# First full version of the audio-tower block in raw Bass: strided depthwise conv, L1-distance attention over eight groups of two batches, and a top-2 mixture of six experts, on five hand-synchronised engines

A Trainium2 kernel in raw Bass, reviewed for correctness before it was run.

## The reference

~~~python
import numpy as np
import jax
import jax.numpy as jnp
def _softmax(x, axis=-1):
    return jax.nn.softmax(x, axis=axis)
def _gelu(x):
    return jax.nn.gelu(x, approximate=True)
def _silu(x):
    return jax.nn.silu(x)
def _sigmoid(x):
    return jax.nn.sigmoid(x)
def _layernorm(x, axis=-1, eps=1e-05):
    m = jnp.mean(x, axis=axis, keepdims=True)
    v = jnp.var(x, axis=axis, keepdims=True)
    return (x - m) / jnp.sqrt(v + eps)
def _scatter_add(tgt, idx, src, axis=0):
    return tgt.at[idx].add(src)
def _segment_sum(src, seg, n):
    return jax.ops.segment_sum(src, seg, n)
kernel_name = 'mk_audio_tower_d1_tok_audfeat256_r4_7dd29d'
def setup_inputs(seed: int=0):
    np.random.seed(seed)
    _w = jnp.asarray
    def _rec_inputs():
        import jax
        import jax.numpy as jnp
        _rk = jax.random.key(seed)
        x = -5.07413e-05 + 0.999912 * jax.random.normal(jax.random.fold_in(_rk, 1), (16, 256, 64), jnp.float32)
        return x
    x = _rec_inputs()
    def _L0_tok_setup():
        import jax, jax.numpy as jnp
        from jax import lax
        import numpy as np
        B, T, C, K, STRIDE = (16, 4000, 64, 5, 2)
        EPS = 0.001
        key = jax.random.key(seed)
        k0, k1, k2, k3 = jax.random.split(key, 4)
        x = jax.random.normal(k0, (B, T, C), dtype=jnp.float32)
        w = jax.random.normal(k1, (K, 1, C), dtype=jnp.float32) * 0.1
        b = jax.random.normal(k2, (C,), dtype=jnp.float32) * 0.01
        gamma = jnp.ones((C,), dtype=jnp.float32)
        beta = jnp.zeros((C,), dtype=jnp.float32)
        alpha = jnp.full((C,), 0.25, dtype=jnp.float32) + 0.01 * jax.random.normal(k3, (C,), dtype=jnp.float32)
        return {'x': x, 'w': w, 'b': b, 'gamma': gamma, 'beta': beta, 'alpha': alpha}
    _L0_tok_all = _L0_tok_setup()
    _L0_tok_in = {k: v for k, v in _L0_tok_all.items() if k in ('w', 'b', 'gamma', 'beta', 'alpha')}
    del _L0_tok_all
    def _L0_attn_setup():
        import jax, jax.numpy as jnp
        import numpy as np
        D_MODEL = 64
        N_HEAD = 8
        def _l1_scores(q, k):
            scale = 1.0 / np.sqrt(q.shape[-1]).astype(np.float32)
            q_sbhw = q.transpose(1, 0, 2, 3)
            def one_query(qs):
                return -jnp.sum(jnp.abs(qs[:, None, :, :] - k), axis=-1) * scale
            s = jax.lax.map(one_query, q_sbhw)
            return s.transpose(1, 0, 2, 3)
        key = jax.random.key(seed)
        ks = jax.random.split(key, 3)
        b, t = (4, 250)
        x = jax.random.normal(ks[0], (b, t, D_MODEL), jnp.float32)
        wqv_w = 0.005 * jax.random.normal(ks[1], (3 * N_HEAD * D_MODEL, D_MODEL), jnp.float32)
        wqv_b = jnp.zeros((3 * N_HEAD * D_MODEL,), jnp.float32)
        wk = 0.005 * jnp.ones((N_HEAD, D_MODEL), jnp.float32)
        fanin_w = 0.005 * jax.random.normal(ks[2], (D_MODEL, D_MODEL), jnp.float32)
        fanin_b = jnp.zeros((D_MODEL,), jnp.float32)
        return dict(x=x, wqv_w=wqv_w, wqv_b=wqv_b, wk=wk, fanin_w=fanin_w, fanin_b=fanin_b)
    _L0_attn_all = _L0_attn_setup()
    _L0_attn_in = {k: v for k, v in _L0_attn_all.items() if k in ('wqv_w', 'wqv_b', 'wk', 'fanin_w', 'fanin_b')}
    del _L0_attn_all
    def _L0_ffn_setup():
        import jax, jax.numpy as jnp
        import numpy as np
        E, D, H, TOP_K = (6, 64, 64, 2)
        ROUTER_H = D // 2
        key = jax.random.key(seed)
        ks = jax.random.split(key, 12)
        s = 1.0 / np.sqrt(D)
        sh = 1.0 / np.sqrt(H)
        sr = 1.0 / np.sqrt(ROUTER_H)
        return {'features': jax.random.normal(ks[0], (8, 1024, D), dtype=jnp.float32), 'router_w1': jax.random.uniform(ks[1], (D, ROUTER_H), jnp.float32, -s, s), 'router_b1': jnp.zeros((ROUTER_H,), jnp.float32), 'router_w2': jax.random.uniform(ks[2], (ROUTER_H, E), jnp.float32, -sr, sr), 'router_b2': jnp.zeros((E,), jnp.float32), 'expert_w1': jax.random.uniform(ks[3], (E, D, H), jnp.float32, -s, s), 'expert_b1': jnp.zeros((E, H), jnp.float32), 'expert_w2': jax.random.uniform(ks[4], (E, H, H), jnp.float32, -sh, sh), 'expert_b2': jnp.zeros((E, H), jnp.float32), 'expert_w3': jax.random.uniform(ks[5], (E, H, D), jnp.float32, -sh, sh), 'expert_b3': jnp.zeros((E, D), jnp.float32)}
    _L0_ffn_all = _L0_ffn_setup()
    _L0_ffn_in = {k: v for k, v in _L0_ffn_all.items() if k in ('router_w1', 'router_b1', 'router_w2', 'router_b2', 'expert_w1', 'expert_b1', 'expert_w2', 'expert_b2', 'expert_w3', 'expert_b3')}
    del _L0_ffn_all
    return {'x': x, 'L0_tok_w': _L0_tok_in['w'], 'L0_tok_b': _L0_tok_in['b'], 'L0_tok_gamma': _L0_tok_in['gamma'], 'L0_tok_beta': _L0_tok_in['beta'], 'L0_tok_alpha': _L0_tok_in['alpha'], 'L0_attn_wqv_w': _L0_attn_in['wqv_w'], 'L0_attn_wqv_b': _L0_attn_in['wqv_b'], 'L0_attn_wk': _L0_attn_in['wk'], 'L0_attn_fanin_w': _L0_attn_in['fanin_w'], 'L0_attn_fanin_b': _L0_attn_in['fanin_b'], 'L0_ffn_router_w1': _L0_ffn_in['router_w1'], 'L0_ffn_router_b1': _L0_ffn_in['router_b1'], 'L0_ffn_router_w2': _L0_ffn_in['router_w2'], 'L0_ffn_router_b2': _L0_ffn_in['router_b2'], 'L0_ffn_expert_w1': _L0_ffn_in['expert_w1'], 'L0_ffn_expert_b1': _L0_ffn_in['expert_b1'], 'L0_ffn_expert_w2': _L0_ffn_in['expert_w2'], 'L0_ffn_expert_b2': _L0_ffn_in['expert_b2'], 'L0_ffn_expert_w3': _L0_ffn_in['expert_w3'], 'L0_ffn_expert_b3': _L0_ffn_in['expert_b3']}
def reference(x, L0_tok_w, L0_tok_b, L0_tok_gamma, L0_tok_beta, L0_tok_alpha, L0_attn_wqv_w, L0_attn_wqv_b, L0_attn_wk, L0_attn_fanin_w, L0_attn_fanin_b, L0_ffn_router_w1, L0_ffn_router_b1, L0_ffn_router_w2, L0_ffn_router_b2, L0_ffn_expert_w1, L0_ffn_expert_b1, L0_ffn_expert_w2, L0_ffn_expert_b2, L0_ffn_expert_w3, L0_ffn_expert_b3):
    import jax
    import jax.numpy as jnp
    def _L0_tok_ref(x, w, b, gamma, beta, alpha):
        import jax, jax.numpy as jnp
        from jax import lax
        import numpy as np
        B, T, C, K, STRIDE = (16, 4000, 64, 5, 2)
        EPS = 0.001
        y = lax.conv_general_dilated(x, w, window_strides=(STRIDE,), padding='SAME', dimension_numbers=('NWC', 'WIO', 'NWC'), feature_group_count=C) + b
        mean = jnp.mean(y, axis=(1, 2), keepdims=True)
        var = jnp.var(y, axis=(1, 2), keepdims=True)
        yn = (y - mean) * lax.rsqrt(var + EPS) * gamma + beta
        return jnp.where(yn > 0, yn, alpha * yn)
    def _L0_attn_ref(x, wqv_w, wqv_b, wk, fanin_w, fanin_b):
        import jax, jax.numpy as jnp
        import numpy as np
        D_MODEL = 64
        N_HEAD = 8
        def _l1_scores(q, k):
            scale = 1.0 / np.sqrt(q.shape[-1]).astype(np.float32)
            q_sbhw = q.transpose(1, 0, 2, 3)
            def one_query(qs):
                return -jnp.sum(jnp.abs(qs[:, None, :, :] - k), axis=-1) * scale
            s = jax.lax.map(one_query, q_sbhw)
            return s.transpose(1, 0, 2, 3)
        b, t, d = x.shape
        h = N_HEAD
        v = (x @ wqv_w.T + wqv_b).reshape(b, t, 3 * h, d)
        q, vf, vb = (v[:, :, :h], v[:, :, h:2 * h], v[:, :, 2 * h:])
        k = x[:, :, None, :] * wk[None, None]
        a = _l1_scores(q, k)
        a = jnp.concatenate([a, jnp.zeros((b, 1, t, h), a.dtype)], axis=1)
        a = jax.nn.softmax(a, axis=1)[:, :t]
        bf = jnp.einsum('bsdh,bshw->bdhw', a, vf)
        bb = jnp.einsum('bdsh,bshw->bdhw', a, vb)
        o = (bf + bb).sum(axis=2).reshape(b, t, d)
        y = o * jax.nn.sigmoid(1.702 * o)
        y = y @ fanin_w.T + fanin_b
        return x + y
    def _L0_ffn_ref(features, router_w1, router_b1, router_w2, router_b2, expert_w1, expert_b1, expert_w2, expert_b2, expert_w3, expert_b3):
        import jax, jax.numpy as jnp
        import numpy as np
        E, D, H, TOP_K = (6, 64, 64, 2)
        ROUTER_H = D // 2
        rh = jax.nn.relu(features @ router_w1 + router_b1)
        expert_logits = jax.nn.softmax(rh @ router_w2 + router_b2, axis=-1)
        top_w, top_i = jax.lax.top_k(expert_logits, TOP_K)
        routing_weights = jax.nn.softmax(top_w, axis=-1)
        h1 = jax.nn.relu(jnp.einsum('bsd,edh->bseh', features, expert_w1) + expert_b1)
        h2 = jax.nn.relu(jnp.einsum('bseh,ehf->bsef', h1, expert_w2) + expert_b2)
        expert_out = jnp.einsum('bsef,efo->bseo', h2, expert_w3) + expert_b3
        sel = jnp.take_along_axis(expert_out, top_i[:, :, :, None], axis=2)
        combined = jnp.sum(sel * routing_weights[..., None], axis=2)
        return combined
    h = _L0_tok_ref(x, L0_tok_w, L0_tok_b, L0_tok_gamma, L0_tok_beta, L0_tok_alpha)
    h = h + _L0_attn_ref(_layernorm(h, axis=-1), L0_attn_wqv_w, L0_attn_wqv_b, L0_attn_wk, L0_attn_fanin_w, L0_attn_fanin_b)
    h = h + _L0_ffn_ref(_layernorm(h, axis=-1), L0_ffn_router_w1, L0_ffn_router_b1, L0_ffn_router_w2, L0_ffn_router_b2, L0_ffn_expert_w1, L0_ffn_expert_b1, L0_ffn_expert_w2, L0_ffn_expert_b2, L0_ffn_expert_w3, L0_ffn_expert_b3)
    return h
_drawn_inputs = setup_inputs
def setup_inputs(seed=0):
    import zlib
    import numpy as np
    out = dict(_drawn_inputs(seed))
    spreads = {'L0_tok_gamma': (1.0, 0.2),
     'L0_tok_beta': (0.0, 0.1),
     'L0_attn_wqv_b': (0.0, 0.8),
     'L0_attn_wk': (0.004999999888241291, 0.6),
     'L0_attn_fanin_b': (0.0, 0.1),
     'L0_ffn_router_b1': (0.0, 0.329),
     'L0_ffn_router_b2': (0.0, 0.1),
     'L0_ffn_expert_b1': (0.0, 0.8),
     'L0_ffn_expert_b2': (0.0, 0.472),
     'L0_ffn_expert_b3': (0.0, 0.1)}
    factors = {'L0_tok_alpha': 3.797, 'L0_attn_wqv_w': 8.0, 'L0_attn_fanin_w': 8.0}
    for name, (base, spread) in spreads.items():
        noise = np.random.default_rng([zlib.crc32(name.encode()), seed]).standard_normal(out[name].shape)
        drawn = base * np.exp(spread * noise) if base else spread * noise
        out[name] = jnp.asarray(drawn.astype(out[name].dtype))
    for name, factor in factors.items():
        out[name] = (out[name] * factor).astype(out[name].dtype)
    return out
~~~

## The kernel

A first version; none has passed the check yet.

The kernel computes the whole block in one launch with T on the partitions. It rewrites |q - x*wk| as |wk| times (2*relu(q/wk - x) - (q/wk - x)). VectorE and ScalarE make the relu pieces, TensorE sums them over channels with a sliding one-hot window into PSUM, and the linear terms enter as a starting matmul and as the bias of Exp. Groups run in register loops with double-buffered D and window, and the next group's q is projected while the current softmax finishes. The expert layers run two experts at a time, the second layer through block-diagonal weights, in a three-stage pipeline.

~~~python
from contextlib import ExitStack
import concourse.bass as bass
from concourse import mybir
F32 = mybir.dt.float32
ALU = mybir.AluOpType
ACT = mybir.ActivationFunctionType
AX = mybir.AxisListType
NB, T_IN, C = 16, 256, 64
TAPS = 5
T = T_IN // 2
NH = 8
P = 128
BG = 2
NG = NB // BG
GC = BG * T
TQ = 4
NJ = 32 // 2
HEADS_PER_BANK = 512 // GC
NE, RH = 6, 32
NP = NE // 2
TINY = 1e-30
CONV_EPS, LN_EPS = 1e-3, 1e-5
CHUNK_B = 4
COLS = {}
_at = 0
for _name, _n in [("ident", P), ("wq", 4 * 2 * C), ("wv", NH * C), ("wk", NH), ("bq", NH), ("fan", P),
                  ("w1", NE * C), ("w2", NP * P), ("w3", NP * C), ("rw1", RH), ("rw2", NE), ("b1", NP),
                  ("b2", NP), ("rb1", 1), ("b3", C), ("pick", NP * P)]:
    COLS[_name] = (_at, _at + _n)
    _at += _n
NCOLS = _at
ROWS = {}
_at = 0
for _name, _n in [("conv_w", TAPS * C), ("conv_b", C), ("gamma", C), ("beta", C), ("alpha", C), ("fan_b", C),
                  ("bv", 2 * NH * C), ("rb2", NE), ("lower", NE * NE)]:
    ROWS[_name] = (_at, _at + _n)
    _at += _n
NROWS = _at
def build(nc, x_pad, cols, rows, out):
    with ExitStack() as ctx:
        def sb(name, shape):
            return ctx.enter_context(nc.sbuf_tensor(name, shape, F32))
        def sem(name):
            return ctx.enter_context(nc.semaphore(name))
        const = sb("const", [P, NCOLS])
        row = sb("row", [P, NROWS])
        x5 = sb("x5", [P, NB, TAPS, C])
        h = sb("h", [P, NB, C])
        base = sb("base", [P, NB, C])
        xn2x = sb("xn2x", [P, NB, 2, C])
        tmp = sb("tmp", [P, NB, C])
        tmp2 = sb("tmp2", [P, NB, C])
        small = sb("small", [P, 8, NB])
        ones = sb("ones", [P, P])
        XT = sb("XT", [P, NB, T])
        x_now = sb("x_now", [P, BG, T])
        x_next = sb("x_next", [P, BG, T])
        neg_x = sb("neg_x", [P, NB, NJ, TQ])
        neg_xw = sb("neg_xw", [P, NB, NH])
        abs_wk = sb("abs_wk", [P, NH])
        sgn_wk = sb("sgn_wk", [P, NH])
        inv_wk = sb("inv_wk", [P, NH])
        wk8 = sb("wk8", [P, NH])
        start_w = sb("start_w", [P, NH, P])
        hot = sb("hot", [P, NH, 62])
        window = sb("window", [P, 2, NH, 32])
        qn = sb("qn", [P, NH, BG, T])
        D = sb("D", [P, 2, TQ, NH * GC])
        V = sb("V", [P, BG, 2, NH * C])
        A = sb("A", [P, NH, BG, T])
        AT = sb("AT", [P, NH, BG, T])
        den = sb("den", [P, NH, BG])
        den1 = sb("den1", [P, NH, BG])
        rden = sb("rden", [P, NH, BG])
        OT = sb("OT", [P, NG, T])
        ps = ctx.enter_context(nc.psum_tensor("ps", [P, 8, 512], F32))
        R = ps[:, 0:4, :].rearrange("p k (h n) -> p (k h) n", n=GC)
        def cst(name):
            a, b = COLS[name]
            return const[:, a:b]
        def rw(name):
            a, b = ROWS[name]
            return row[:, a:b]
        ident = cst("ident")
        wq = cst("wq").rearrange("p (m n) -> p m n", m=4)
        wv = cst("wv")
        Dt = D[:, 0, :, :].rearrange("p g n -> p (g n)")
        Du = D[:, 1, :, :].rearrange("p g n -> p (g n)")
        gate = Dt[:, 0:1024]
        yT = Dt[:, 1024:2048].rearrange("p (g t) -> p g t", g=NG)
        X2T = Dt[:, 2048:3072].rearrange("p (g t) -> p g t", g=NG)
        rhT = Dt[:, 3072:5120].rearrange("p (i g t) -> p i g t", i=2, g=NG)
        cwT = Dt[:, 5120:7168].rearrange("p (i g t) -> p i g t", i=2, g=NG)
        H1 = Du[:, 0:1024].rearrange("p (k n) -> p k n", k=2)
        H2 = Du[:, 1024:2048].rearrange("p (k n) -> p k n", k=2)
        H2c = Du[:, 2048:3072].rearrange("p (k n) -> p k n", k=2)
        result = Du[:, 3072:4096].rearrange("p (b c) -> p b c", b=NB)
        rt = Du[:, 4096:4096 + 8 * 96].rearrange("p (k b e) -> p k b e", k=8, e=NE)
        rank6 = Du[:, 5120:5120 + 2 * 576].rearrange("p (k b e f) -> p k b e f", k=2, b=NB, e=NE)
        const_loaded, rows_loaded = sem("const_loaded"), sem("rows_loaded")
        x_loaded = [sem(f"x_loaded{i}") for i in range(NB // CHUNK_B)]
        dve_step = sem("dve_step")
        pool_step = sem("pool_step")
        wk_ready = sem("wk_ready")
        stat_ready, stat_summed = sem("stat_ready"), sem("stat_summed")
        act_in, act_out = sem("act_in"), sem("act_out")
        xn_ready, xt_psum, xt_ready = sem("xn_ready"), sem("xt_psum"), sem("xt_ready")
        neg_x_ready = sem("neg_x_ready")
        xw_psum, xw_ready = sem("xw_psum"), sem("xw_ready")
        base_ready = sem("base_ready")
        x_copied = sem("x_copied")
        qp_ready = sem("qp_ready")
        q_ready = sem("q_ready")
        vp_ready, v_ready = sem("vp_ready"), sem("v_ready")
        win_ready = sem("win_ready")
        dve_half, act_half = sem("dve_half"), sem("act_half")
        half_free = sem("half_free")
        e_ready = sem("e_ready")
        norm_step = sem("norm_step")
        a_ready = sem("a_ready")
        tp_ready, at_ready = sem("tp_ready"), sem("at_ready")
        o_done, o_saved = sem("o_done"), sem("o_saved")
        y_ready, fan_done = sem("y_ready"), sem("fan_done")
        x2_ready, x2t_psum, x2t_ready = sem("x2_ready"), sem("x2t_psum"), sem("x2t_ready")
        rh_psum, rh_ready, logit_psum = sem("rh_psum"), sem("rh_ready"), sem("logit_psum")
        cw_ready, cwt_psum, cwt_ready = sem("cw_ready"), sem("cwt_psum"), sem("cwt_ready")
        h1_psum, h1_ready = sem("h1_psum"), sem("h1_ready")
        h2_psum, h2_ready = sem("h2_psum"), sem("h2_ready")
        h2c_ready = sem("h2c_ready")
        y_psum, result_ready, stored = sem("y_psum"), sem("result_ready"), sem("stored")
        NHALF = 2 * NJ // 2
        BANKS = 4
        ACT_PIECES = ((0, 1), (2, 1), (3, 1))
        CHUNKS = [(i, g) for g in range(0, NG, CHUNK_B) for i in range(2)]
        UNITS = [(n, p) for n in range(len(CHUNKS)) for p in range(NP)]
        block = ctx.enter_context(nc.Block())
        @block.sync
        def _(sp):
            for k in range(NB // CHUNK_B):
                b = slice(k * CHUNK_B, (k + 1) * CHUNK_B)
                for first, n in ((0, 2), (2, 2), (4, 1)):
                    src = x_pad[b, first:first + T_IN, :].rearrange("b (t r) c -> t b r c", r=2)[:, :, 0:n, :]
                    sp.dma_start(x5[:, b, first:first + n, :], src).then_inc(x_loaded[k], 16)
            for n, (i, g) in enumerate(CHUNKS):
                sp.wait_ge(result_ready, n + 1)
                view = out.rearrange("(g i) t c -> i t g c", i=2)[i, :, g:g + CHUNK_B, :]
                mine = result.rearrange("p (g i) c -> p i g c", i=2)[:, i, g:g + CHUNK_B, :]
                sp.dma_start(view, mine).then_inc(stored, 16)
            sp.wait_ge(stored, 16 * len(CHUNKS))
        @block.gpsimd
        def _(pool):
            steps = [0]
            def step(ins):
                steps[0] += 1
                ins.then_inc(pool_step, 1)
                pool.wait_ge(pool_step, steps[0])
            step(nc.gpsimd.memset(ones[:], 1.0))
            step(nc.gpsimd.memset(hot[:], 0.0))
            pool.wait_ge(wk_ready, 1)
            step(nc.gpsimd.tensor_copy(hot[0:C, :, 30], abs_wk[0:C, :]))
            step(nc.gpsimd.tensor_copy(hot[C:P, :, 31], abs_wk[C:P, :]))
            step(nc.gpsimd.tensor_scalar(start_w[:], abs_wk[:].unsqueeze(2).to_broadcast([P, NH, P]), -0.25, None,
                                         ALU.mult))
            pool.wait_ge(xn_ready, 1)
            step(nc.gpsimd.tensor_tensor(base[:], h[:], xn2x[:, :, 0, :], ALU.add))
            nc.gpsimd.tensor_tensor(base[:], base[:], rw("fan_b").unsqueeze(1).to_broadcast([P, NB, C]),
                                    ALU.add).then_inc(base_ready, 1)
            def group(G, last):
                pool.wait_ge(vp_ready, G * BG + BG)
                flat = XT[:].rearrange("p b t -> p (b t)")
                copy = nc.gpsimd.tensor_copy(x_now[:].rearrange("p b t -> p (b t)"), flat[:, bass.ds(G * GC, GC)])
                if not last:
                    copy = nc.gpsimd.tensor_copy(x_next[:].rearrange("p b t -> p (b t)"),
                                                 flat[:, bass.ds(G * GC + GC, GC)])
                copy.then_inc(x_copied, 1)
                with pool.Fori(0, NJ // 2) as J:
                    for half in range(2):
                        pool.wait_ge(half_free, G * NHALF + J * 2 + (half + 1))
                        nc.gpsimd.tensor_copy(window[:, half, :, :],
                                              hot[:, :, bass.ds(J * -4 + (30 - 2 * half), 32)]).then_inc(win_ready, 1)
            pool.wait_ge(xt_ready, 4)
            with pool.Fori(0, NG - 1) as G:
                group(G, False)
            group(NG - 1, True)
        def relu_piece(engine, G, J, half, g, b):
            dst = D[:, half, g, :].rearrange("p (h b t) -> p h b t", h=NH, b=BG)[:, :, b, :]
            minus_x = neg_x[:].rearrange("p b j g -> p (b j g)")[
                :, bass.ds(G * (BG * NJ * TQ) + J * (2 * TQ) + (b * NJ * TQ + half * TQ + g), 1)]
            if engine is nc.scalar:
                return nc.scalar.activation(dst, qn[:, :, b, :], ACT.Relu, bias=minus_x)
            return nc.vector.tensor_scalar(dst, qn[:, :, b, :], minus_x, 0.0, ALU.add, ALU.max)
        PIECES = [(g, b) for g in range(TQ) for b in range(BG)]
        @block.scalar
        def _(act):
            act.dma_start(const[:], cols).then_inc(const_loaded, 16)
            act.dma_start(row[:], rows.partition_broadcast(P)).then_inc(rows_loaded, 16)
            act.wait_ge(act_in, 1)
            nc.scalar.activation(tmp2[:], tmp[:], ACT.Square).then_inc(act_out, 1)
            act.wait_ge(act_in, 2)
            nc.scalar.activation(small[:, 2, :], small[:, 1, :], ACT.Sqrt).then_inc(act_out, 1)
            act.wait_ge(act_in, 3)
            nc.scalar.activation(tmp2[:], tmp[:], ACT.Relu).then_inc(act_out, 1)
            act.wait_ge(act_in, 4)
            nc.scalar.activation(tmp2[:], tmp[:], ACT.Square).then_inc(act_out, 1)
            act.wait_ge(act_in, 5)
            nc.scalar.activation(small[:, 2, :], small[:, 1, :], ACT.Sqrt).then_inc(act_out, 1)
            for k in range(4):
                act.wait_ge(xt_psum, k + 1)
                nc.scalar.activation(XT[:, 4 * k:4 * k + 4, :],
                                     ps[:, k, :].rearrange("p (b t) -> p b t", b=4), ACT.Copy).then_inc(xt_ready, 1)
            def group(G, last):
                act.wait_ge(q_ready, G * 2 + 2)
                with act.Fori(0, NJ // 2) as J:
                    for half in range(2):
                        act.wait_ge(half_free, G * NHALF + J * 2 + (half + 1))
                        for g, b in ACT_PIECES:
                            piece = relu_piece(nc.scalar, G, J, half, g, b)
                        piece.then_inc(act_half, 1)
                act.wait_ge(half_free, G * NHALF + (NHALF + 2))
                for k in range(BANKS):
                    for hd in range(HEADS_PER_BANK * k, HEADS_PER_BANK * (k + 1)):
                        for b in range(BG):
                            e = nc.scalar.activation(
                                A[:, hd, b, :], R[:, hd, b * T:(b + 1) * T], ACT.Exp, scale=-0.25,
                                bias=neg_xw[:].rearrange("p b h -> p (b h)")[:, bass.ds(G * (BG * NH) + (b * NH + hd), 1)],
                                accum_out=den[:, hd, b:b + 1])
                    e.then_inc(e_ready, 1)
                for k in range(BANKS):
                    act.wait_ge(tp_ready, G * BANKS + (k + 1))
                    nc.scalar.activation(AT[:, 2 * k:2 * k + 2, :, :],
                                         ps[:, 4 + k % 2, :].rearrange("p (h b t) -> p h b t", h=2, b=BG),
                                         ACT.Copy).then_inc(at_ready, 1)
            act.wait_ge(xw_ready, 1)
            act.wait_ge(neg_x_ready, 8)
            with act.Fori(0, NG - 1) as G:
                group(G, False)
            group(NG - 1, True)
            act.wait_ge(o_saved, NG)
            nc.scalar.activation(gate, OT[:].rearrange("p g t -> p (g t)"), ACT.Exp, scale=-1.702).then_inc(act_out, 1)
            act.wait_ge(act_in, 6)
            nc.scalar.activation(tmp2[:], tmp[:], ACT.Square).then_inc(act_out, 1)
            act.wait_ge(act_in, 7)
            nc.scalar.activation(small[:, 2, :], small[:, 1, :], ACT.Sqrt).then_inc(act_out, 1)
            for k in range(2):
                act.wait_ge(x2t_psum, k + 1)
                nc.scalar.activation(X2T[:, 4 * k:4 * k + 4, :],
                                     ps[:, k, :].rearrange("p (g t) -> p g t", g=4), ACT.Copy).then_inc(x2t_ready, 1)
            for n, (i, g) in enumerate(CHUNKS):
                act.wait_ge(rh_psum, n + 1)
                nc.scalar.activation(rhT[0:RH, i, g:g + CHUNK_B, :],
                                     ps[0:RH, 2 + n, :].rearrange("p (g t) -> p g t", g=CHUNK_B),
                                     ACT.Relu, bias=cst("rb1")[0:RH, :]).then_inc(rh_ready, 1)
            act.wait_ge(act_in, 8)
            nc.scalar.activation(rt[:, 1], rt[:, 0], ACT.Exp).then_inc(act_out, 1)
            act.wait_ge(act_in, 9)
            nc.scalar.activation(rt[:, 3], rt[:, 2], ACT.Exp).then_inc(act_out, 1)
            for k in range(4):
                act.wait_ge(cwt_psum, k + 1)
                nc.scalar.activation(cwT[0:NE, :, :, :].rearrange("p i g t -> p (i g t)")[:, 512 * k:512 * k + 512],
                                     ps[0:NE, k, :], ACT.Copy).then_inc(cwt_ready, 1)
            for u, (n, p) in enumerate(UNITS):
                act.wait_ge(h1_psum, u + 1)
                if u >= 2:
                    act.wait_ge(h2_psum, u - 1)
                nc.scalar.activation(H1[:, u % 2, :], ps[:, u % 2, :], ACT.Relu,
                                     bias=cst("b1")[:, p:p + 1]).then_inc(h1_ready, 1)
                act.wait_ge(h2_psum, u + 1)
                if u >= 2:
                    act.wait_ge(h2c_ready, u - 1)
                nc.scalar.activation(H2[:, u % 2, :], ps[:, 2 + u % 2, :], ACT.Relu,
                                     bias=cst("b2")[:, p:p + 1]).then_inc(h2_ready, 1)
        @block.vector
        def _(dve):
            steps = [0]
            def step(ins):
                steps[0] += 1
                ins.then_inc(dve_step, 1)
                dve.wait_ge(dve_step, steps[0])
            def over_c(ap):
                return ap.unsqueeze(2).to_broadcast([P, NB, C])
            def over_b(ap):
                return ap.unsqueeze(1).to_broadcast([P, NB, C])
            dve.wait_ge(const_loaded, 16)
            step(nc.vector.tensor_scalar(inv_wk[:], cst("wk"), -1.0, None, ALU.mult))
            step(nc.vector.tensor_tensor(abs_wk[:], cst("wk"), inv_wk[:], ALU.max))
            step(nc.vector.tensor_scalar(abs_wk[:], abs_wk[:], TINY, None, ALU.max))
            step(nc.vector.tensor_scalar(sgn_wk[:], cst("wk"), 0.0, 2.0, ALU.is_ge, ALU.mult))
            step(nc.vector.tensor_scalar(sgn_wk[:], sgn_wk[:], -1.0, None, ALU.add))
            step(nc.vector.reciprocal(inv_wk[:], abs_wk[:]))
            step(nc.vector.tensor_tensor(inv_wk[:], inv_wk[:], sgn_wk[:], ALU.mult))
            nc.vector.tensor_scalar(wk8[:], abs_wk[:], -0.125, None, ALU.mult).then_inc(wk_ready, 1)
            dve.wait_ge(rows_loaded, 16)
            for k in range(NB // CHUNK_B):
                b = slice(k * CHUNK_B, (k + 1) * CHUNK_B)
                dve.wait_ge(x_loaded[k], 48)
                flat = x5[:, b, :, :].rearrange("p b k c -> p b (k c)")
                step(nc.vector.tensor_tensor(flat, flat, rw("conv_w").unsqueeze(1).to_broadcast([P, CHUNK_B, TAPS * C]),
                                             ALU.mult))
                step(nc.vector.tensor_reduce(tmp[:, b, :], x5[:, b, :, :].rearrange("p b k c -> p b c k"),
                                             AX.X, ALU.add))
            step(nc.vector.tensor_tensor(tmp[:], tmp[:], over_b(rw("conv_b")), ALU.add))
            nc.vector.tensor_reduce(small[:, 0, :], tmp[:], AX.X, ALU.add).then_inc(stat_ready, 1)
            dve.wait_ge(stat_summed, 1)
            step(nc.vector.tensor_scalar(small[:, 3, :], ps[:, 0, 0:NB], 1.0 / (T * C), None, ALU.mult))
            nc.vector.tensor_tensor(tmp[:], tmp[:], over_c(small[:, 3, :]), ALU.subtract).then_inc(act_in, 1)
            dve.wait_ge(act_out, 1)
            nc.vector.tensor_reduce(small[:, 0, :], tmp2[:], AX.X, ALU.add).then_inc(stat_ready, 1)
            dve.wait_ge(stat_summed, 2)
            def root(source, scale, eps, turn):
                nc.vector.tensor_scalar(small[:, 1, :], source, scale, eps, ALU.mult, ALU.add).then_inc(act_in, 1)
                dve.wait_ge(act_out, turn)
                step(nc.vector.reciprocal(small[:, 3, :], small[:, 2, :]))
                step(nc.vector.tensor_tensor(small[:, 3, :], small[:, 3, :], small[:, 1, :], ALU.mult))
                step(nc.vector.tensor_tensor(small[:, 3, :], small[:, 3, :], small[:, 2, :], ALU.add))
                step(nc.vector.tensor_scalar(small[:, 3, :], small[:, 3, :], 0.5, None, ALU.mult))
                step(nc.vector.reciprocal(small[:, 5, :], small[:, 3, :]))
            root(ps[:, 0, NB:2 * NB], 1.0 / (T * C), CONV_EPS, 2)
            step(nc.vector.tensor_tensor(h[:], over_b(rw("gamma")), over_c(small[:, 5, :]), ALU.mult))
            step(nc.vector.tensor_tensor(tmp[:], tmp[:], h[:], ALU.mult))
            step(nc.vector.tensor_tensor(tmp[:], tmp[:], over_b(rw("beta")), ALU.add))
            nc.vector.tensor_scalar(h[:], tmp[:], 0.0, None, ALU.min).then_inc(act_in, 1)
            dve.wait_ge(act_in, 3)
            step(nc.vector.tensor_tensor(h[:], h[:], over_b(rw("alpha")), ALU.mult))
            dve.wait_ge(act_out, 3)
            step(nc.vector.tensor_tensor(h[:], h[:], tmp2[:], ALU.add))
            def layer_norm(source, turn):
                step(nc.vector.tensor_reduce(small[:, 0, :], source, AX.X, ALU.add))
                step(nc.vector.tensor_scalar(small[:, 4, :], small[:, 0, :], 1.0 / C, None, ALU.mult))
                nc.vector.tensor_tensor(tmp[:], source, over_c(small[:, 4, :]), ALU.subtract).then_inc(act_in, 1)
                dve.wait_ge(act_out, turn)
                step(nc.vector.tensor_reduce(small[:, 0, :], tmp2[:], AX.X, ALU.add))
                root(small[:, 0, :], 1.0 / C, LN_EPS, turn + 1)
            layer_norm(h[:], 4)
            nc.vector.tensor_tensor(xn2x[:, :, 0, :], tmp[:], over_c(small[:, 5, :]), ALU.mult)
            nc.vector.tensor_tensor(xn2x[:, :, 1, :], tmp[:], over_c(small[:, 5, :]), ALU.mult).then_inc(xn_ready, 1)
            for k in range(4):
                dve.wait_ge(xt_ready, k + 1)
                for parity in range(2):
                    half = slice(C * parity, C * parity + C)
                    src = XT[half, 4 * k:4 * k + 4, :].rearrange("p b (g j i) -> p i b j g", g=TQ, i=2)[:, parity, :, :, :]
                    for b in range(4):
                        ins = nc.vector.tensor_scalar(neg_x[half, 4 * k + b, :, :], src[:, b, :, :], -1.0, None,
                                                      ALU.mult)
                    ins.then_inc(neg_x_ready, 1)
            dve.wait_ge(xw_psum, 1)
            nc.vector.tensor_copy(neg_xw[:], ps[:, 4, 0:NB * NH].rearrange("p (b h) -> p b h", b=NB)).then_inc(xw_ready, 1)
            def save_q(G):
                for turn in range(2):
                    dve.wait_ge(qp_ready, G * 2 + (turn + 1))
                    for bank in range(2):
                        for k in range(2):
                            hd = 4 * bank + 2 * turn + k
                            ins = nc.vector.tensor_scalar(
                                qn[:, hd, :, :],
                                ps[:, 4 + 2 * turn + bank, k * GC:(k + 1) * GC].rearrange("p (b t) -> p b t", b=BG),
                                cst("bq")[:, hd:hd + 1], inv_wk[:, hd:hd + 1], ALU.add, ALU.mult)
                    ins.then_inc(q_ready, 1)
            def group(G, last):
                with dve.Fori(0, NJ // 2) as J:
                    dve.wait_ge(q_ready, G * 2 + 2)
                    for half in range(2):
                        dve.wait_ge(half_free, G * NHALF + J * 2 + (half + 1))
                        for g, b in PIECES:
                            if (g, b) not in ACT_PIECES:
                                piece = relu_piece(nc.vector, G, J, half, g, b)
                        piece.then_inc(dve_half, 1)
                if not last:
                    dve.wait_ge(act_half, G * NHALF + NHALF)
                    save_q(G + 1)
                for b in range(BG):
                    dve.wait_ge(vp_ready, G * BG + (BG + b + 1))
                    nc.vector.tensor_tensor(V[:, b, :, :], ps[:, 4 + 2 * b:6 + 2 * b, :],
                                            rw("bv").rearrange("p (d n) -> p d n", d=2), ALU.add).then_inc(v_ready, 1)
                for k in range(BANKS):
                    hs = slice(HEADS_PER_BANK * k, HEADS_PER_BANK * (k + 1))
                    dve.wait_ge(e_ready, G * BANKS + (k + 1))
                    nc.vector.tensor_scalar(den1[:, hs, :], den[:, hs, :], 1.0, None, ALU.add).then_inc(norm_step, 1)
                    dve.wait_ge(norm_step, G * (2 * BANKS) + (2 * k + 1))
                    nc.vector.reciprocal(rden[:, hs, :], den1[:, hs, :]).then_inc(norm_step, 1)
                    dve.wait_ge(norm_step, G * (2 * BANKS) + (2 * k + 2))
                    nc.vector.tensor_tensor(A[:, hs, :, :], A[:, hs, :, :],
                                            rden[:, hs, :].unsqueeze(3).to_broadcast([P, HEADS_PER_BANK, BG, T]),
                                            ALU.mult).then_inc(a_ready, 1)
            def save_o(G):
                dve.wait_ge(o_done, G + 1)
                nc.vector.tensor_copy(OT[:].rearrange("p g t -> p (g t)")[:, bass.ds(G * T, T)],
                                      ps[:, 6, 0:T]).then_inc(o_saved, 1)
            save_q(0)
            with dve.Fori(0, NG - 1) as G:
                group(G, False)
                save_o(G)
            group(NG - 1, True)
            save_o(NG - 1)
            dve.wait_ge(act_out, 6)
            step(nc.vector.tensor_scalar(gate, gate, 1.0, None, ALU.add))
            step(nc.vector.reciprocal(gate, gate))
            nc.vector.tensor_tensor(yT, OT[:], gate.rearrange("p (g t) -> p g t", g=NG), ALU.mult).then_inc(y_ready, 1)
            dve.wait_ge(base_ready, 1)
            dve.wait_ge(fan_done, 1)
            step(nc.vector.tensor_tensor(h[:].rearrange("p b c -> p (b c)").rearrange("p (k n) -> p k n", k=2),
                                         base[:].rearrange("p b c -> p (b c)").rearrange("p (k n) -> p k n", k=2),
                                         ps[:, 0:2, :], ALU.add))
            step(nc.vector.tensor_reduce(small[:, 0, :], h[:], AX.X, ALU.add))
            step(nc.vector.tensor_scalar(small[:, 4, :], small[:, 0, :], 1.0 / C, None, ALU.mult))
            nc.vector.tensor_tensor(tmp[:], h[:], over_c(small[:, 4, :]), ALU.subtract).then_inc(act_in, 1)
            dve.wait_ge(act_out, 7)
            step(nc.vector.tensor_reduce(small[:, 0, :], tmp2[:], AX.X, ALU.add))
            root(small[:, 0, :], 1.0 / C, LN_EPS, 8)
            nc.vector.tensor_tensor(tmp[:], tmp[:], over_c(small[:, 5, :]), ALU.mult).then_inc(x2_ready, 1)
            def over_e(ap):
                return ap.unsqueeze(2).to_broadcast([P, NB, NE])
            dve.wait_ge(logit_psum, 1)
            step(nc.vector.tensor_tensor(rt[:, 4], ps[:, 6, 0:NB * NE].rearrange("p (b e) -> p b e", e=NE),
                                         rw("rb2").unsqueeze(1).to_broadcast([P, NB, NE]), ALU.add))
            step(nc.vector.tensor_reduce(small[:, 6, :], rt[:, 4], AX.X, ALU.max))
            nc.vector.tensor_tensor(rt[:, 0], rt[:, 4], over_e(small[:, 6, :]), ALU.subtract).then_inc(act_in, 1)
            dve.wait_ge(act_out, 9)
            step(nc.vector.tensor_reduce(small[:, 6, :], rt[:, 1], AX.X, ALU.add))
            step(nc.vector.reciprocal(small[:, 7, :], small[:, 6, :]))
            nc.vector.tensor_tensor(rt[:, 2], rt[:, 1], over_e(small[:, 7, :]), ALU.mult).then_inc(act_in, 1)
            dve.wait_ge(act_in, 9)
            mine = rt[:, 2].unsqueeze(3).to_broadcast([P, NB, NE, NE])
            other = rt[:, 2].unsqueeze(2).to_broadcast([P, NB, NE, NE])
            lower = rw("lower").rearrange("p (e f) -> p e f", e=NE).unsqueeze(1).to_broadcast([P, NB, NE, NE])
            step(nc.vector.tensor_tensor(rank6[:, 0], other, mine, ALU.is_equal))
            step(nc.vector.tensor_tensor(rank6[:, 0], rank6[:, 0], lower, ALU.mult))
            step(nc.vector.tensor_tensor(rank6[:, 1], other, mine, ALU.is_gt))
            step(nc.vector.tensor_tensor(rank6[:, 0], rank6[:, 0], rank6[:, 1], ALU.add))
            step(nc.vector.tensor_reduce(rt[:, 5], rank6[:, 0], AX.X, ALU.add))
            step(nc.vector.tensor_scalar(rt[:, 6], rt[:, 5], 1.5, None, ALU.is_lt))
            dve.wait_ge(act_out, 10)
            step(nc.vector.tensor_tensor(rt[:, 6], rt[:, 6], rt[:, 3], ALU.mult))
            step(nc.vector.tensor_reduce(small[:, 6, :], rt[:, 6], AX.X, ALU.add))
            step(nc.vector.reciprocal(small[:, 7, :], small[:, 6, :]))
            nc.vector.tensor_tensor(rt[:, 7], rt[:, 6], over_e(small[:, 7, :]), ALU.mult).then_inc(cw_ready, 1)
            def finish_chunk(n):
                i, g = CHUNKS[n]
                dve.wait_ge(y_psum, NP * (n + 1))
                where = slice(g, g + CHUNK_B)
                nc.vector.tensor_tensor(
                    result.rearrange("p (g i) c -> p i g c", i=2)[:, i, where, :],
                    h[:].rearrange("p (g i) c -> p i g c", i=2)[:, i, where, :],
                    ps[:, 6 + n % 2, 0:CHUNK_B * C].rearrange("p (g c) -> p g c", g=CHUNK_B),
                    ALU.add).then_inc(result_ready, 1)
            for u, (n, p) in enumerate(UNITS):
                dve.wait_ge(h2_ready, u + 1)
                if u >= 2:
                    dve.wait_ge(y_psum, u - 1)
                nc.vector.tensor_tensor(H2c[:, u % 2, :], H2[:, u % 2, :], ps[:, 4 + u % 2, :],
                                        ALU.mult).then_inc(h2c_ready, 1)
                if p == 0 and n >= 1:
                    finish_chunk(n - 1)
            finish_chunk(len(CHUNKS) - 1)
        @block.tensor
        def _(pe):
            pe.sem_inc(half_free, 2)
            pe.sem_inc(vp_ready, BG)
            pe.wait_ge(pool_step, 1)
            for k in range(2):
                pe.wait_ge(stat_ready, k + 1)
                nc.tensor.matmul(ps[:, 0, k * NB:(k + 1) * NB], ones[:], small[:, 0, :], start=(k == 0), stop=True,
                                 skip_group_check=True).then_inc(stat_summed, 1)
            pe.wait_ge(xn_ready, 1)
            for b in range(NB):
                ins = nc.tensor.transpose(ps[:, b // 4, (b % 4) * T:(b % 4 + 1) * T],
                                          xn2x[:, b, :, :].rearrange("p i c -> p (i c)"), ident)
                if b % 4 == 3:
                    ins.then_inc(xt_psum, 1)
            pe.wait_ge(xt_ready, 4)
            for b in range(NB):
                ins = nc.tensor.matmul(ps[:, 4, b * NH:(b + 1) * NH], XT[0:C, b, :], wk8[0:C, :],
                                       start=(b == 0), stop=True, skip_group_check=True)
            ins.then_inc(xw_psum, 1)
            def project_q(x):
                for turn in range(2):
                    for k in range(2):
                        for half in range(2):
                            rows = slice(C * half, C * half + C)
                            ins = nc.tensor.matmul(ps[:, 4 + 2 * turn + half, k * GC:(k + 1) * GC],
                                                   wq[rows, 2 * turn + k, :],
                                                   x[rows, :, :],
                                                   start=(k == 0), stop=True, skip_group_check=True)
                    ins.then_inc(qp_ready, 1)
            def start_distances(G):
                pe.wait_ge(q_ready, G * 2 + 2)
                for hd in range(NH):
                    nc.tensor.matmul(R[:, hd, :], start_w[:, hd, :], qn[:, hd, :, :],
                                     start=(hd % HEADS_PER_BANK == 0), stop=False, skip_group_check=True)
            def group(G, last):
                with pe.Fori(0, NJ // 2) as J:
                    for half in range(2):
                        pe.wait_ge(win_ready, G * NHALF + J * 2 + (half + 1))
                        pe.wait_ge(dve_half, G * NHALF + J * 2 + (half + 1))
                        pe.wait_ge(act_half, G * NHALF + J * 2 + (half + 1))
                        for hd in range(NH):
                            for g in range(TQ):
                                ins = nc.tensor.matmul(R[32 * g:32 * g + 32, hd, :], window[:, half, hd, :],
                                                       D[:, half, g, hd * GC:(hd + 1) * GC],
                                                       start=False, stop=False, skip_group_check=True,
                                                       tile_position=(0, 32 * g))
                        ins.then_inc(half_free, 1)
                pe.wait_ge(x_copied, G + 1)
                if not last:
                    project_q(x_next)
                for b in range(BG):
                    if last:
                        pe.wait_ge(q_ready, G * 2 + 2)
                    else:
                        pe.wait_ge(q_ready, G * 2 + (3 + b))
                    for half in range(2):
                        rows = slice(C * half, C * half + C)
                        ins = nc.tensor.matmul(ps[:, 4 + 2 * b + half, :], x_now[rows, b, :], wv[rows, :],
                                               start=True, stop=True)
                    ins.then_inc(vp_ready, 1)
                if not last:
                    pe.wait_ge(e_ready, G * BANKS + BANKS)
                    start_distances(G + 1)
                pe.wait_ge(v_ready, G * BG + BG)
                for k in range(BANKS):
                    pe.wait_ge(a_ready, G * BANKS + (k + 1))
                    if k >= 2:
                        pe.wait_ge(at_ready, G * BANKS + (k - 1))
                    for n in range(HEADS_PER_BANK * BG):
                        ins = nc.tensor.transpose(ps[:, 4 + k % 2, n * T:(n + 1) * T],
                                                  A[:, 2 * k + n // 2, n % 2, :], ident)
                    ins.then_inc(tp_ready, 1)
                for k in range(BANKS):
                    pe.wait_ge(at_ready, G * BANKS + (k + 1))
                    for hd in range(HEADS_PER_BANK * k, HEADS_PER_BANK * (k + 1)):
                        for d in range(2):
                            for b in range(BG):
                                attn = (AT, A)[d]
                                ins = nc.tensor.matmul(ps[C * b:C * b + C, 6, 0:T],
                                                       V[:, b, d, hd * C:(hd + 1) * C], attn[:, hd, b, :],
                                                       start=(hd == 0 and d == 0), stop=(hd == NH - 1 and d == 1),
                                                       skip_group_check=True)
                ins.then_inc(o_done, 1)
                if not last:
                    pe.wait_ge(o_saved, G + 1)
            pe.wait_ge(xw_ready, 1)
            project_q(XT[:, 0:BG, :])
            pe.wait_ge(pool_step, 5)
            start_distances(0)
            with pe.Fori(0, NG - 1) as G:
                group(G, False)
            group(NG - 1, True)
            pe.wait_ge(y_ready, 1)
            for g in range(NG):
                ins = nc.tensor.matmul(ps[:, g // 4, (g % 4) * P:(g % 4 + 1) * P], yT[:, g, :], cst("fan"),
                                       start=(g % 4 == 0), stop=True, skip_group_check=True)
            ins.then_inc(fan_done, 1)
            pe.wait_ge(x2_ready, 1)
            for g in range(NG):
                ins = nc.tensor.transpose(ps[:, g // 4, (g % 4) * P:(g % 4 + 1) * P],
                                          tmp[:, BG * g:BG * g + BG, :].rearrange("p b c -> p (b c)"), ident)
                if g % 4 == 3:
                    ins.then_inc(x2t_psum, 1)
            for n, (i, g) in enumerate(CHUNKS):
                pe.wait_ge(x2t_ready, g // 4 + 1)
                half = slice(C * i, C * i + C)
                nc.tensor.matmul(ps[0:RH, 2 + n, :], cst("rw1")[half, :], X2T[half, g:g + CHUNK_B, :],
                                 start=True, stop=True).then_inc(rh_psum, 1)
            for b in range(NB):
                g, i = b // 2, b % 2
                pe.wait_ge(rh_ready, (g // 4) * 2 + i + 1)
                ins = nc.tensor.matmul(ps[:, 6, b * NE:(b + 1) * NE], rhT[0:RH, i, g, :], cst("rw2")[0:RH, :],
                                       start=(b == 0), stop=True, skip_group_check=True)
            ins.then_inc(logit_psum, 1)
            pe.wait_ge(cw_ready, 1)
            for i in range(2):
                for g in range(NG):
                    n = i * NG + g
                    ins = nc.tensor.transpose(ps[0:NE, n // 4, (n % 4) * T:(n % 4 + 1) * T], rt[:, 7, 2 * g + i, :], ident)
                    if n % 4 == 3:
                        ins.then_inc(cwt_psum, 1)
            pe.wait_ge(cwt_ready, 4)
            def first_layer(u):
                n, p = UNITS[u]
                i, g = CHUNKS[n]
                half = slice(C * i, C * i + C)
                if u >= 2:
                    pe.wait_ge(h1_ready, u - 1)
                nc.tensor.matmul(ps[:, u % 2, :], cst("w1")[half, p * P:(p + 1) * P], X2T[half, g:g + CHUNK_B, :],
                                 start=True, stop=True).then_inc(h1_psum, 1)
            def second_layer(u):
                n, p = UNITS[u]
                i, g = CHUNKS[n]
                if u >= 2:
                    pe.wait_ge(h2c_ready, u - 1)
                nc.tensor.matmul(ps[:, 4 + u % 2, :], cst("pick")[0:NE, p * P:(p + 1) * P],
                                 cwT[0:NE, i, g:g + CHUNK_B, :], start=True, stop=True)
                pe.wait_ge(h1_ready, u + 1)
                nc.tensor.matmul(ps[:, 2 + u % 2, :], cst("w2")[:, p * P:(p + 1) * P], H1[:, u % 2, :],
                                 start=True, stop=True).then_inc(h2_psum, 1)
            def third_layer(u):
                n, p = UNITS[u]
                i, g = CHUNKS[n]
                if p == 0 and n >= 2:
                    pe.wait_ge(result_ready, n - 1)
                if p == 0:
                    for k in range(CHUNK_B):
                        nc.tensor.matmul(ps[:, 6 + n % 2, k * C:(k + 1) * C], cwT[0:NE, i, g + k, :],
                                         cst("b3")[0:NE, :], start=(k == 0), stop=False, skip_group_check=True)
                pe.wait_ge(h2c_ready, u + 1)
                for k in range(CHUNK_B):
                    ins = nc.tensor.matmul(ps[:, 6 + n % 2, k * C:(k + 1) * C], H2c[:, u % 2, k * T:(k + 1) * T],
                                           cst("w3")[:, p * C:(p + 1) * C], start=False, stop=(p == NP - 1),
                                           skip_group_check=True)
                ins.then_inc(y_psum, 1)
            for u in range(len(UNITS) + 2):
                if u < len(UNITS):
                    first_layer(u)
                if 1 <= u <= len(UNITS):
                    second_layer(u - 1)
                if u >= 2:
                    third_layer(u - 2)
def _pack(inputs):
    import numpy as np
    g = {k: np.asarray(v) for k, v in inputs.items()}
    dt = g["x"].dtype
    x_pad = np.zeros((NB, T_IN + 4, C), dt)
    x_pad[:, 1:T_IN + 1] = g["x"]
    wqv_t = g["L0_attn_wqv_w"].T
    cols = np.zeros((P, NCOLS), dt)
    def put(name, rows, value):
        a, b = COLS[name]
        cols[rows, a:b] = value.reshape(value.shape[0], -1)
    put("ident", slice(0, P), np.eye(P, dtype=dt))
    q_t = wqv_t[:, :NH * C].reshape(C, NH, 1, C)
    q_t = np.concatenate([q_t, q_t], axis=2)
    v_t = wqv_t[:, NH * C:]
    bq = g["L0_attn_wqv_b"][:NH * C].reshape(NH, C).T
    fan_t = g["L0_attn_fanin_w"].T
    w1 = g["L0_ffn_expert_w1"].transpose(1, 0, 2)
    for i in range(2):
        rows = slice(C * i, C * i + C)
        put("wq", rows, q_t[:, 4 * i:4 * i + 4])
        put("wv", rows, v_t[:, NH * C * i:NH * C * (i + 1)])
        put("wk", rows, g["L0_attn_wk"].T)
        put("bq", rows, bq)
        put("w1", rows, w1)
        put("rw1", rows, g["L0_ffn_router_w1"])
        put("w3", rows, g["L0_ffn_expert_w3"][i::2].transpose(1, 0, 2))
        put("b1", rows, g["L0_ffn_expert_b1"][i::2].T)
        put("b2", rows, g["L0_ffn_expert_b2"][i::2].T)
        a = COLS["fan"][0] + C * i
        cols[rows, a:a + C] = fan_t
        for p in range(NP):
            a = COLS["w2"][0] + p * P + C * i
            cols[rows, a:a + C] = g["L0_ffn_expert_w2"][2 * p + i]
            a = COLS["pick"][0] + p * P + C * i
            cols[2 * p + i, a:a + C] = 1
    put("rw2", slice(0, RH), g["L0_ffn_router_w2"])
    put("rb1", slice(0, RH), g["L0_ffn_router_b1"].reshape(RH, 1))
    put("b3", slice(0, NE), g["L0_ffn_expert_b3"])
    lower = np.tril(np.ones((NE, NE), dt), -1)
    parts = {"conv_w": g["L0_tok_w"], "conv_b": g["L0_tok_b"], "gamma": g["L0_tok_gamma"], "beta": g["L0_tok_beta"],
             "alpha": g["L0_tok_alpha"], "fan_b": g["L0_attn_fanin_b"], "bv": g["L0_attn_wqv_b"][NH * C:],
             "rb2": g["L0_ffn_router_b2"], "lower": lower}
    rows = np.concatenate([parts[name].reshape(-1) for name in ROWS]).reshape(NROWS)
    return {"x_pad": x_pad, "cols": cols, "rows": rows}
def kernel(**inputs):
    import concourse.bacc as _bacc
    from concourse.bass_utils import run_bass_kernel_spmd as _run
    arrays = _pack(inputs)
    nc = _bacc.Bacc("TRN2", target_bir_lowering=False, num_devices=1)
    args = [nc.dram_tensor(name, a.shape, mybir.dt.from_np(a.dtype), kind="ExternalInput").ap()
            for name, a in arrays.items()]
    out = nc.dram_tensor("out", (NB, T, C), F32, kind="ExternalOutput").ap()
    build(nc, *args, out)
    return _run(nc, [arrays], core_ids=[0]).results[0]["out"]
~~~

## The check

The check is the build for the chip, then a run in the instruction-level simulator with its race detector on. The run must end, and the outputs must be finite and agree with the reference within bounds. The ways it can end:

A. it passes
B. a data race: two accesses to the same memory (SBUF, PSUM or DRAM) that nothing orders, a PSUM bank conflict among them
C. a semaphore race: a wait that different increments can meet, or an increment or clear that is not ordered with a wait and can change what the wait sees
D. deadlock or hang: instructions wait on each other for ever, whether the build finds the cycle, the simulator stops, or the run times out
E. NaN or inf turns up in an output or on the way
F. wrong values: finite, but they differ from the reference by more than the check allows
G. a read of memory that was never written or still holds another tile's data, or an access out of bounds
H. the build refuses the kernel: no space, an operand or instruction that the hardware rules do not allow, or a check of the builder such as low-precision accumulation
I. the chip stops the program with an error

## The review, before the run

**Half-step ring (D, window).** `pe.sem_inc(half_free, 2)` gives two credits, and each half adds one. For half n = 16G+2J+half, producers wait for n+1, so n-1 halves are done and buffer n%2 (last used by n-2) is free. PE waits for n+1 on `win_ready`, `dve_half` and `act_half`, each raised once per half. ScalarE's `G * NHALF + (NHALF + 2)` means all sixteen halves. Safe.

**qn.** `save_q(G + 1)` overwrites qn after `act_half` reaches 16G+16. PE's `start_distances(G)` precedes matmuls whose `half_free` VectorE has already seen. VectorE's own read-after-write is covered by `dve.wait_ge(q_ready, G * 2 + 2)`. Safe.

**neg_x.** VectorE writes it and later reads it as a scalar without waiting on `neg_x_ready`. The order comes from `xw_ready` -> PE `project_q` -> `qp_ready` -> `save_q`. Safe, given in-order completion on VectorE.

**PSUM banks 4-7.**
- q uses 4+2*turn+half. V for b reuses 4+2b only after `q_ready` 2G+3+b.
- Transposes in 4 and 5 wait for `v_ready`, and from k=2 for `at_ready` 4G+k-1.
- The output sum in 6 follows all V reads. `pe.wait_ge(o_saved, G + 1)` protects it from the next q.

No two engines share a bank unordered.

**PSUM banks 0-3 (R).** `start=(hd % HEADS_PER_BANK == 0)` clears a bank once. The odd head overwrites the cleared columns, and the 32-row window matmuls accumulate over set bits. The Trainium skill's page "PSUM — Partial Sum Buffer" gives this per bank and quadrant. Restarting waits for `e_ready` 4G+4. R never gets `stop=True`; every R matmul has `skip_group_check`.

**A, AT, V, den, x_now, x_next.** ScalarE rewrites A and AT after group G's halves, which PE starts only after the previous output is saved. V follows `save_o`. Pool's copies wait for `vp_ready` 2G+2, which starts at 2 and gains 2 per group. `norm_step` gains 8 per group, matching its waits.

**Deadlock.** PE needs q_ready, then e_ready, v_ready and a_ready, then at_ready. VectorE needs act_half, qp_ready, vp_ready, e_ready and o_done in that order, with no cycle. `act_in` reaches 9 and `act_out` 10, matching the waits. At unit 3n the expert pipeline waits for `y_psum` 3n, and PE's third layer of unit 3n-1 needs only H2c already issued.

**DMA.** Each x chunk has three loads of 16 and one wait for 48; the stores have one wait for 64. No partial count is used.

**Indices.** Key = 32g+4J+2half+parity in both window (30-4J-2half, from 30 down to 0, width 32, array 62) and neg_x (128G+8J+64b+4half+g). Conv padding is 1 left, with tap 4 reading every second row from 4 to 258 of 260. q heads are 4*bank+2*turn+k on both sides. V order is forward then backward; AT serves forward and A backward. Fan, w2 and pick are block-diagonal with zeros loaded from the host.

**Algebra.** `start_w` = -0.25|wk| summed over both parity copies gives -0.5Σ|wk|q/wk. Times -0.25, plus the bias -0.125Σ|wk|x, this gives the logit. Softmax runs over queries on the free axis, and `den + 1` is the appended zero. Logits are at most about 0, so Exp is safe without a maximum. The rank with `lower` breaks ties as top_k does.

**Space.** About 185 KiB per partition against roughly 208 usable; about 60 semaphores of the 256 on the core, of which some are reserved. All PSUM is taken. D is reused after the loop, behind `o_saved`.

**Instruction rules.** Each VectorE instruction has at most one PSUM tensor. Pool touches only SBUF. Paired SBUF inputs start on the same partition. Output at partition 96 passes `tile_position` explicitly.

**Least trust.** `minus_x` and the Exp bias are [P,1] operands at a register-held offset (`bass.ds(..., 1)`), many per loop body. If the builder refuses them or runs short of registers, the build stops. Second is the router matmul starting checked groups in banks 2 and 3, where R was left without a stop.

Chances: A 61%, B 7%, C 4%, D 4%, E 1%, F 8%, G 2%, H 12%, I 1%.
Forecast: A

## The result

The version passed the check.

## Why

The only run is this version, and it passed. No variant was run, so each slip below is "not run".

**Half-step ring.** `pe.sem_inc(half_free, 2)` gives two credits, and each half adds one through `ins.then_inc(half_free, 1)`. Producers wait for `G * NHALF + J * 2 + (half + 1)`. For half n that is n+1, so n-1 halves are done and the last reader of buffer n%2 has finished. A third credit would let a producer overwrite D or window while PE still reads it (not run).

**First group's start.** Pool waits on `vp_ready` before its copies and windows. Within a group PE raises `vp_ready` only after all 16 halves, and each half needs a window. `pe.sem_inc(vp_ready, BG)` opens that circle, and VectorE's wait `G * BG + (BG + b + 1)` allows for the offset. Without the credit, Pool would stand at `vp_ready` and PE at `win_ready` for ever (not run).

**Accumulation in banks 0 to 3.** The Trainium skill's page "PSUM — Partial Sum Buffer" says a first matmul clears the written-bits of the whole bank in the quadrants it writes. `start=(hd % HEADS_PER_BANK == 0)` therefore clears once per bank. The odd head overwrites clear columns, and the window matmuls then add. With a start on every head, the odd head would clear the even head's bits. That head's first window matmul would then wipe the starting term: wrong values with no error (not run). In bank 6 both batches start, but on partitions 0-63 and 64-127, which are different quadrants.

**Banks 4 to 7.** PE waits for `q_ready` before V takes q's banks, and for `v_ready` before the transposes. From k=2, `pe.wait_ge(at_ready, G * BANKS + (k - 1))` holds PE until ScalarE has emptied the bank. A count one lower would let the third transpose set overwrite bank 4 during that copy (not run).

**qn and bank 6.** These are ordered twice. `save_q(G + 1)` waits for `act_half`, but `qp_ready` already implies it, because PE projects the next q after halves that waited for `act_half`. `pe.wait_ge(o_saved, G + 1)` is likewise covered. The next group's halves wait for `dve_half`, which VectorE raises only after `save_o(G)`.

**Expert pipeline.** H1 is reused after `h2_psum` u-1, H2 after `h2c_ready` u-1, and H2c after `y_psum` u-1. In each case unit u-2 has been consumed. Bank `6 + n % 2` returns after `result_ready` n-1, so chunk n-2 has been added.

**Values.** The key index is 32g+4J+2half+parity in both `window` and `neg_x`. R holds Σ|wk|relu minus half Σ|wk|q/wk. Scale -0.25 and the bias from `wk8` turn that into the reference logit. AT has queries on partitions, which the forward einsum sums over; A has keys there, which the backward one sums over.

**Build.** Register-offset scalars and many semaphores were accepted.

The run does not settle how much numeric margin remains, or whether any single wait is necessary.

## On a chip

The Trainium skill's page "ScalarE: Activation LUTs" gives measured chip errors for Exp of up to 165 ULP over inputs in [1,2), and the kernel ranks experts by exact comparison of values built from Exp, so a near tie could choose another expert on a chip. Nothing shown says how the simulator's tables compare, and no chip run or timing is shown.

## The review in hindsight

The forecast was right. Three steps carried it: the count of `half_free` credits against reuse of D and window, the bank-by-bank order for 4 to 7, and the matching of `window` with `neg_x` by index. The `act_in` 9 and `act_out` 10 counts also hold when recounted.

One reason was true but not the whole protection. The review says `pe.wait_ge(o_saved, G + 1)` protects bank 6 from the next q. The `dve_half` waits of the next group already do that, since VectorE raises them after `save_o`. The verdict is unaffected, but a reader could take that wait for the only guard.

The expert pipeline got one deadlock sentence. The reuse of H1, H2, H2c and banks 0 to 7 there was not worked out, although those rings reuse memory as tightly as the attention loop. The first doubt under "Least trust" concerned builder acceptance; the printed code does not close it, and the passing check did.

## What to carry to other kernels

In a hand-synchronised ring, write each wait as "how many consumers are done" and compare it with the last user of that slot, including the initial credits. For a credit given before the loop, check that every other wait on the same semaphore allows for it. Where several accumulations share a PSUM bank, check that, while they are open together, only the first matmul issued per bank and quadrant starts a group and that they use disjoint columns. Before calling a wait the guard, look for another path that already orders the same two accesses.
